# Graph network stack: two attention layers, edge messages, and gated recurrent updates

A Trainium2 kernel in raw Bass, and a series of changes to it. Each change is traced through the code, then its result is given.

The kernel runs batches two to a turn and unrolls each turn into 128 lots, with the middle turns in a hardware loop. All engines but sync walk the same lots: the vector and scalar engines share the blocks of a lot according to `ACT_BLOCKS`, and the tensor engine consumes them through a ring of eight semaphore places. Between the lots, stages named in tables such as `L1` and `L3` do the normalisations, projections, attention and recurrent steps for other batches. Layer 3 runs five gated steps per pair through the PSUM banks `R0` and `R1`, with the state in `h3T`. Counting semaphores order the work between engines, and the wait values inside the turns are worked out from the turn and step number.

## The inputs

The reference program's inputs, by name, type and shape:

~~~text
x: float32 [64, 256, 128]
adj: float32 [256, 256]
L0_gnn_b_lin: float32 [256]
L0_gnn_a: float32 [256]
L1_gnn_Wi: float32 [128, 128]
L1_gnn_bi: float32 [128]
L1_gnn_We: float32 [256, 1]
L1_gnn_be: float32 [1]
L1_gnn_Wn: float32 [256, 128]
L1_gnn_bn: float32 [128]
L1_gnn_Wm: float32 [256, 128]
L1_gnn_bm: float32 [128]
L2_gnn_q: float32 [128, 128]
L2_gnn_k: float32 [128, 128]
L2_gnn_v: float32 [128, 128]
L3_gnn_w3_w: float32 [128, 256]
L3_gnn_w3_b: float32 [128]
L3_gnn_u3_w: float32 [128, 128]
L3_gnn_u3_b: float32 [128]
L3_gnn_w4_w: float32 [128, 256]
L3_gnn_w4_b: float32 [128]
L3_gnn_w5_w: float32 [128, 256]
L3_gnn_w5_b: float32 [128]
L3_gnn_u5_w: float32 [128, 128]
L3_gnn_u5_b: float32 [128]
~~~

## The kernel

This version passes the check below. Parts that the changes do not touch are left out, as marked.

~~~python
from contextlib import ExitStack
import concourse.bass as bass
from concourse import mybir
F32 = mybir.dt.float32
ALU = mybir.AluOpType
ACT = mybir.ActivationFunctionType
AXIS = mybir.AxisListType
P = 128
N = 256
NB = N // P
E = 256
EC = E // P
NEG_SLOPE0 = 0.2
MASK_ALPHA1 = 0.005
LN_EPS = 1e-5
STEPS = 5
LOGIT_BOUND2 = 8.0
GROUPS = 4
ROWS = P // GROUPS
LOTS_B = EC * ROWS
LOTS = 2 * LOTS_B
BLOCKS = GROUPS * NB
RING = 8
ROUNDS = LOTS // RING
LEAD = 4
POST = dict(score=5, exp=6, transpose=10, copy=11, aggregate=12, tanh=14, residual=15)
PRE = dict(stats=40, norm=43, transpose=46, copy=48, project=56, evacuate=61)
LN1 = dict(stats=17, norm=20, transpose=22, copy=24)
L1 = dict(project=26, exp=28, elu=29, edge_terms=31, edge_copy=33, tanh=34, mask=36, aggregate=39, agg_copy=42,
          receive=44, recv_exp=46, recv_elu=47, out=50, residual=53)
LN2 = dict(stats=56, norm=59, transpose=68, copy=70)
L2 = dict(project=73, copy=77, scores=80, tanh=84, exp=86, mask=89, aggregate=94, residual=100)
LN3 = dict(stats=2, norm=5, transpose=8, copy=10)
L3_AT, L3_PERIOD = 12, 22
L3 = dict(message=0, copy=2, gates=4, reset=8, update=9, candidate=11, tanh=13, state=15, transpose=18, back=20)
SRC_COLS = slice(2 * N - 4, 2 * N)
LOADS_COUNT = 24
DVE_CONST_TURNED, DVE_CONST_ALL = 10, 12
VECTOR_BLOCK, SCALAR_BLOCK = 2.63, 3.57
def stage_costs():
    vector, scalar = [0.0] * LOTS, [0.0] * LOTS
    def put(costs, table, at, **stages):
        for name, cost in stages.items():
            costs[at + table[name]] += cost
    for half in (0, LOTS_B):
        put(vector, POST, half, score=7, transpose=1.5, residual=3.4)
        put(scalar, POST, half, exp=10, copy=4.8, tanh=5)
        put(vector, PRE, half, stats=5.5, evacuate=8.5)
        put(scalar, PRE, half, norm=5, copy=2.6, evacuate=4.8)
    for ln in (LN1, LN2, LN3):
        put(vector, ln, 0, stats=11, norm=10 if ln is not LN3 else 0)
        put(scalar, ln, 0, norm=10 if ln is LN3 else 0, copy=4.8)
    put(vector, L1, 0, elu=10, edge_copy=1.3, mask=12, agg_copy=6, recv_elu=10, residual=6)
    put(scalar, L1, 0, exp=5.7, edge_copy=4.8, tanh=14.2, agg_copy=4.8, recv_exp=5.7)
    put(vector, L2, 0, copy=6, mask=11.4, residual=11.8)
    put(scalar, L2, 0, copy=4.8, tanh=9.6, exp=9.5)
    for s in range(STEPS):
        put(vector, L3, L3_AT + s * L3_PERIOD, update=6, state=18)
        put(scalar, L3, L3_AT + s * L3_PERIOD, copy=4.8, reset=5.7, update=5.7, tanh=5.7, back=4.8 if s < STEPS - 1 else 0)
    return vector, scalar
def share_blocks():
    vector, scalar = stage_costs()
    shares, v, s = [], 0.0, 0.0
    for t in range(LOTS):
        n = min(range(1, BLOCKS), key=lambda n: max(v + (BLOCKS - n) * VECTOR_BLOCK, s + n * SCALAR_BLOCK))
        shares.append(n)
        v += (BLOCKS - n) * VECTOR_BLOCK + vector[t]
        s += n * SCALAR_BLOCK + scalar[t]
    return shares
ACT_BLOCKS = share_blocks()
def gnn_stack(nc, x, adj, L0_b, L0_a, L1_Wi, L1_bi, L1_We, L1_be, L1_Wn, L1_bn, L1_Wm, L1_bm, L2_q, L2_k, L2_v,
              L3_w3_w, L3_w3_b, L3_u3_w, L3_u3_b, L3_w4_w, L3_w4_b, L3_w5_w, L3_w5_b, L3_u5_w, L3_u5_b, out):
    BATCHES = x.shape[0]
    PAIRS = BATCHES // 2
    x_rows = x.rearrange("b (r p) d -> b p r d", p=P)
    out_rows = out.rearrange("b (r p) d -> b p r d", p=P)
    class Turn:
        def __init__(self, m=None, it=None):
            self.m, self.it = m, it
            self.has_main = it is not None or m < PAIRS
            self.has_post = [it is not None or 1 <= m <= PAIRS, self.has_main]
            self.has_l12 = it is not None or 1 <= m <= PAIRS
            self.has_l3 = it is not None or m >= 2
            self.pre_next = it is not None or m < PAIRS - 1
        def at(self, per_turn, more):
            if self.it is None:
                return per_turn * self.m + more
            return self.it * per_turn + (2 * per_turn + more)
    def need(eng, sem, value):
        if isinstance(value, int) and value <= 0:
            return
        eng.wait_ge(sem, value)
    def run_turns(eng, body):
        for m in range(2):
            body(Turn(m=m))
        with eng.Fori(0, PAIRS - 3) as it:
            body(Turn(it=it))
        for m in range(PAIRS - 1, PAIRS + 2):
            body(Turn(m=m))
    with ExitStack() as ctx:
        def sb(name, shape):
            return ctx.enter_context(nc.sbuf_tensor(name, shape, F32))
        def bank(name):
            return ctx.enter_context(nc.psum_tensor(name, [P, 512], F32))
        def sem(name):
            return ctx.enter_context(nc.semaphore(name))
# ... lines 107 to 111 left out
        A = sb("A", [P, NB, N])
        AT = sb("AT", [P, NB, N])
# ... lines 114 to 137 left out
        G = sb("G", [P, P])
# ... lines 139 to 143 left out
        U = sb("U", [P, 2, EC, N])
        V = sb("V", [P, 2, EC, N])
# ... lines 146 to 165 left out
        OUT = sb("OUT", [P, 4, P])
# ... lines 167 to 185 left out
        YT = sb("YT", [P, 2 * N])
        HV = sb("HV", [P, 4, P + 1])
# ... lines 188 to 193 left out
        tr = sb("tr", [P, 2 * N])
        tz = sb("tz", [P, 2 * N])
        rh = sb("rh", [P, 2 * N])
        cand = sb("cand", [P, 2 * N])
        diff = sb("diff", [P, 2 * N])
        gated = sb("gated", [P, 2 * N])
        S = [bank("S0"), bank("S1")]
        V_bank = [bank("V0"), bank("V1")]
        PA, PB = bank("PA"), bank("PB")
        R0, R1 = bank("R0"), bank("R1")
        loaded = sem("loaded")
        gp_const, dve_const, pe_const = sem("gp_const"), sem("dve_const"), sem("pe_const")
        by_dve = [sem(f"by_dve{n}") for n in range(RING)]
        by_act = [sem(f"by_act{n}") for n in range(RING)]
        freed = [sem(f"freed{n}") for n in range(RING)]
        x_loaded, pre_stats, pre_mv, pre_eps, pre_rstd = (sem(n) for n in "x_loaded pre_stats pre_mv pre_eps pre_rstd".split())
        pre_shift, h0_ready, h0T_psum, h0T_ready = (sem(n) for n in "pre_shift h0_ready h0T_psum h0T_ready".split())
        uv_psum, u_ready, v_ready = (sem(n) for n in "uv_psum u_ready v_ready".split())
        max_ready, exp_bias_ready, prob_ready = (sem(n) for n in "max_ready exp_bias_ready prob_ready".split())
        probT_psum, probT_ready, inv_ready, half_inv_ready = (sem(n) for n in "probT_psum probT_ready inv_ready half_inv_ready".split())
        attn_psum, tanh0_ready, x1_ready = (sem(n) for n in "attn_psum tanh0_ready x1_ready".split())
        ln_stats = [sem(f"ln{n}_stats") for n in (1, 2, 3)]
        ln_mv = [sem(f"ln{n}_mv") for n in (1, 2, 3)]
        ln_eps = [sem(f"ln{n}_eps") for n in (1, 2, 3)]
        ln_rstd = [sem(f"ln{n}_rstd") for n in (1, 2, 3)]
        ln_normed = [sem(f"ln{n}_normed") for n in (1, 2)]
        ln3_shift = sem("ln3_shift")
        hT_psum = [sem(f"h{n}T_psum") for n in (1, 2, 3)]
        hT_ready = [sem(f"h{n}T_ready") for n in (1, 2, 3)]
        xh_psum, xh_exp, xh_min, xhT_ready = (sem(n) for n in "xh_psum xh_exp xh_min xhT_ready".split())
        edge_psum, src_ready, xh_ready, edge_tanh, edge_ready = (sem(n) for n in "edge_psum src_ready xh_ready edge_tanh edge_ready".split())
        agg1_psum, aggT_ready, selfT_ready = (sem(n) for n in "agg1_psum aggT_ready selfT_ready".split())
        recv_psum, recv_exp, recv_min, recvT_ready = (sem(n) for n in "recv_psum recv_exp recv_min recvT_ready".split())
        out1_psum, x2_ready = sem("out1_psum"), sem("x2_ready")
        y_psum, yT_ready, hv_ready, logit_psum, tanh2_ready = (sem(n) for n in "y_psum yT_ready hv_ready logit_psum tanh2_ready".split())
        exp2_ready, weight2_ready, agg2_psum, inv2_ready, x3_ready = (sem(n) for n in "exp2_ready weight2_ready agg2_psum inv2_ready x3_ready".split())
        x3_held, h3_ready = sem("x3_held"), sem("h3_ready")
        m_psum, mT_ready, gates_psum, tr_ready, tz_ready, rh_ready = (sem(n) for n in "m_psum mT_ready gates_psum tr_ready tz_ready rh_ready".split())
        cand_psum, cand_ready, diff_ready, gated_ready = (sem(n) for n in "cand_psum cand_ready diff_ready gated_ready".split())
        state_ready, state_psum, state_back = (sem(n) for n in "state_ready state_psum state_back".split())
        out_ready, out_stored = sem("out_ready"), sem("out_stored")
        block = ctx.enter_context(nc.Block())
        @block.sync
        def _(sp):
            def load(dst, src):
                sp.dma_start(dst, src, allow_slow_non_contiguous=True).then_inc(loaded, 16)
                count[0] += 1
            count = [0]
            sp.sem_inc(out_stored, 16)
            sp.dma_start(X0[:, 0], x_rows[0]).then_inc(x_loaded, 16)
            load(A[:], adj.rearrange("(r p) j -> p r j", p=P))
            load(a_col[:], L0_a.rearrange("(c p) -> p c", p=P))
# ... lines 246 to 257 left out
            for n, w in enumerate((L3_w3_w, L3_w4_w, L3_w5_w)):
                load(raw3[:, n], w)
            load(rawu[:, 0], L3_u3_w)
            load(rawu[:, 1], L3_u5_w)
            assert count[0] == LOADS_COUNT, count
            def body(turn):
                for y in range(2):
                    if turn.has_main and (y == 0 or turn.pre_next):
                        need(sp, x1_ready, turn.at(2, y))
                        b = turn.at(2, y + 1)
                        sp.dma_start(X0[:, 1 - y], x_rows[b] if isinstance(b, int) else x_rows[bass.ds(b, 1)].rearrange("o p r d -> (o p) r d")).then_inc(x_loaded, 16)
                if turn.has_l3:
                    sp.wait_ge(out_ready, turn.at(1, -1))
                    for y in range(2):
                        b = turn.at(2, y - 4)
                        dst = out_rows[b] if isinstance(b, int) else out_rows[bass.ds(b, 1)].rearrange("o p r d -> (o p) r d")
                        sp.dma_start(dst, OUT[:, NB * y:NB * y + NB]).then_inc(out_stored, 16)
                if turn.has_l12:
                    sp.wait_ge(x3_ready, turn.at(1, 0))
                    sp.dma_start(X3_held[:], X3[:]).then_inc(x3_held, 16)
            run_turns(sp, body)
            sp.wait_ge(out_stored, 16 * (BATCHES + 1))
        @block.gpsimd
        def _(gp):
            gp.memset(ident[:], 0.0).then_inc(gp_const, 1)
            gp.wait_ge(gp_const, 1)
            gp.affine_select(out=ident[:], in_=ident[:], compare_op=ALU.not_equal, fill=1.0, base=0,
                             pattern=[[-1, P]], channel_multiplier=1).then_inc(gp_const, 1)
            gp.wait_ge(dve_const, 1)
            def norm_factors(mean, var_, with_shift, rstd_, width, sem_in, sem_eps, sem_rstd, value):
                gp.wait_ge(sem_in, value)
                if with_shift:
                    gp.tensor_tensor(with_shift[0], mean, minus_one[:, 0:width], ALU.mult)
                gp.tensor_tensor(var_[1], var_[0], eps[:, 0:width], ALU.add).then_inc(sem_eps, 1)
                gp.wait_ge(sem_eps, value)
                gp.tensor_tensor(rstd_, var_[1], minus_half[:, 0:width], ALU.pow).then_inc(sem_rstd, 1)
                if with_shift:
                    gp.wait_ge(sem_rstd, value)
                    gp.tensor_tensor(with_shift[1], with_shift[0], rstd_, ALU.mult).then_inc(with_shift[2], 1)
            def pre(value):
                norm_factors(mv0[:, :, 0], (mv0[:, :, 1], var0[:]), (minus_mean0[:], shift0[:], pre_shift), rstd0[:], NB,
                             pre_mv, pre_eps, pre_rstd, value)
            def norm(n, turn):
                norm_factors(mv[:, n, :, 0], (mv[:, n, :, 1], var[:, n]),
                             (minus_mean3[:], shift3[:], ln3_shift) if n == 2 else None, rstd[:, n], 4,
                             ln_mv[n], ln_eps[n], ln_rstd[n], turn.at(1, -(n // 2)))
            pre(1)
            def body(turn):
                for t in range(LOTS):
                    y, p = divmod(t, LOTS_B)
                    if p == PRE["stats"] and turn.has_main and (y == 0 or turn.pre_next):
                        pre(turn.at(2, y + 2))
                    for n, (ln, runs) in enumerate(((LN1, turn.has_l12), (LN2, turn.has_l12), (LN3, turn.has_l3))):
                        if t == ln["stats"] and runs:
                            norm(n, turn)
            run_turns(gp, body)
        @block.vector
        def _(dve):
            chain = [1]
            def constant(ins):
                chain[0] += 1
                ins.then_inc(dve_const, 1)
                dve.wait_ge(dve_const, chain[0])
            dve.memset(eps[:], LN_EPS)
            dve.memset(minus_one[:], -1.0)
            dve.memset(minus_half[:], -0.5).then_inc(dve_const, 1)
            dve.memset(ones[:], 1.0)
            dve.memset(HV[:, :, P:P + 1], 1.0)
# ... lines 326 to 333 left out
            constant(dve.tensor_copy(a_lin_wide[:], a_lin[:].unsqueeze(2).to_broadcast([P, EC, P])))
            constant(dve.tensor_scalar(bias3[:, 0:2], bias3[:, 0:2], 0.5, None, ALU.mult))
            dve.wait_ge(pe_const, 1)
            constant(dve.tensor_copy(AT[:], R0[:].rearrange("p (r i) -> p r i", r=NB)))
            constant(dve.tensor_scalar(maskT_tmp[:], AT[:], 0.0, -0.5 * MASK_ALPHA1, ALU.not_equal, ALU.mult))
            constant(dve.tensor_scalar(maskT_tmp[:], maskT_tmp[:], 0.5 * MASK_ALPHA1, None, ALU.add))
            constant(dve.scalar_tensor_tensor(maskT[:], AT[:], 0.5, maskT_tmp[:], ALU.mult, ALU.add))
            dve.wait_ge(pe_const, 2)
            dve.tensor_copy(turned[:, 0:3], R1[:, 0:3 * P].rearrange("p (n k) -> p n k", n=3))
            dve.tensor_scalar(turned[:, 3], R1[:, 3 * P:4 * P], 0.5, None, ALU.mult)
            constant(dve.tensor_copy(W345[:], PB[:, 0:3 * P].rearrange("p (n k) -> p n k", n=3)))
            at_const_ready = chain[0]
            dve.wait_ge(pe_const, 3)
            dve.tensor_copy(G[:], R0[:, 0:P])
            constant(dve.tensor_copy(w_lin[:], R1[:, 0:3]))
            dve.tensor_copy(w2_lin_wide[:], w_lin[:, 1:2].to_broadcast([P, P]))
            constant(dve.tensor_scalar(A_bias[:], A[:], w_lin[:, 2:3], None, ALU.add))
            assert (at_const_ready, chain[0]) == (DVE_CONST_TURNED, DVE_CONST_ALL), (at_const_ready, chain[0])
            def blocks(turn, t):
                y, p = divmod(t, LOTS_B)
                row, c = divmod(p, EC)
                place, rnd = t % RING, t // RING
# ... lines 356 to 365 left out
            def pre(p, y, value):
                if p == PRE["stats"]:
                    dve.wait_ge(x_loaded, value * 16)
                    for r in range(NB):
                        last = dve.bn_stats(st0[:, r], X0[:, y, r])
                    last.then_inc(pre_stats, 1)
                    dve.wait_ge(pre_stats, value)
                    dve.memset(wait_carrier[:], 0.0)
                    for r in range(NB):
                        last = dve.bn_aggr(mv0[:, r], st0[:, r])
                    last.then_inc(pre_mv, 1)
                if p == PRE["evacuate"]:
                    dve.wait_ge(uv_psum, value)
                    dve.tensor_copy(lin_i[:, y], PA[:, N:N + NB])
                    for c in range(EC):
                        last = dve.tensor_scalar(U[:, y, c], PB[:, c * N:(c + 1) * N], b0_col[:, c:c + 1], None, ALU.add)
                    last.then_inc(u_ready, 1)
            def post(p, y, value, lots_done):
                if p == POST["score"]:
                    dve.wait_ge(freed[RING - 1], lots_done)
                    dve.tensor_reduce(neg_max[:], S[y][:].rearrange("p (r j) -> p r j", r=NB), AXIS.X, ALU.max,
                                      negate=True).then_inc(max_ready, 1)
                    dve.wait_ge(max_ready, value)
                    for r in range(NB):
# ... lines 390 to 392 left out
                if p == POST["transpose"]:
                    dve.wait_ge(prob_ready, value)
                    dve.reciprocal(inv_sum[:], row_sum[:]).then_inc(inv_ready, 1)
                    dve.wait_ge(inv_ready, value)
                    dve.tensor_scalar(half_inv[:], inv_sum[:], 0.5, None, ALU.mult).then_inc(half_inv_ready, 1)
                if p == POST["residual"]:
                    dve.wait_ge(tanh0_ready, value)
                    dve.scalar_tensor_tensor(X1[:, NB * y:NB * y + NB], tanh0[:], 0.5, X0[:, y], ALU.mult,
                                             ALU.add).then_inc(x1_ready, 1)
            def norm(t, ln, n, src, pair):
                if t == ln["stats"]:
                    for r in range(4):
                        last = dve.bn_stats(st[:, n, r], src[:, r])
                    last.then_inc(ln_stats[n], 1)
                    dve.wait_ge(ln_stats[n], pair)
                    dve.memset(wait_carrier[:], 0.0)
                    for r in range(4):
                        last = dve.bn_aggr(mv[:, n, r], st[:, n, r])
                    last.then_inc(ln_mv[n], 1)
                if t == ln["norm"] and n < 2:
                    dve.wait_ge(ln_rstd[n], pair)
                    for r in range(4):
                        last = dve.tensor_scalar(normed[:, n, r], src[:, r], mv[:, n, r, 0:1], rstd[:, n, r:r + 1],
                                                 ALU.subtract, ALU.mult)
                    last.then_inc(ln_normed[n], 1)
            def elu(bank_, bias, exp_, dst, sem_exp, sem_min, sem_out, turn):
                dve.wait_ge(sem_exp, turn.at(1, 0))
                dve.tensor_scalar(exp_[:], exp_[:], 1.0, 1.0, ALU.min, ALU.subtract).then_inc(sem_min, 1)
                dve.wait_ge(sem_min, turn.at(1, 0))
                dve.scalar_tensor_tensor(dst[:], bank_[:], bias, exp_[:], ALU.add, ALU.max).then_inc(sem_out, 1)
            def layer1(t, turn):
                pair = turn.at(1, 0)
# ... lines 425 to 429 left out
                if t == L1["edge_copy"]:
                    dve.wait_ge(edge_psum, pair)
                    dve.tensor_scalar(src_bias[:], PA[:, SRC_COLS], be[:], 0.5, ALU.add, ALU.mult).then_inc(src_ready, 1)
                if t == L1["mask"]:
                    dve.wait_ge(edge_tanh, pair)
# ... lines 435 to 437 left out
                if t == L1["agg_copy"]:
                    dve.wait_ge(agg1_psum, pair)
                    dve.tensor_tensor(selfT[:], xhT[:], S[1][:], ALU.mult).then_inc(selfT_ready, 1)
                if t == L1["recv_elu"]:
                    elu(V_bank[1], cols[:, 1:2], exp1r, recvT, recv_exp, recv_min, recvT_ready, turn)
                if t == L1["residual"]:
                    dve.wait_ge(out1_psum, pair)
                    dve.tensor_tensor(X2[:], S[1][:].rearrange("p (r d) -> p r d", r=4), X1[:],
                                      ALU.add).then_inc(x2_ready, 1)
            def layer2(t, turn):
                pair = turn.at(1, 0)
# ... lines 449 to 454 left out
                if t == L2["mask"]:
                    dve.wait_ge(exp2_ready, pair)
                    dve.tensor_tensor(weight2[:], weight2[:], AT[:].unsqueeze(1).to_broadcast([P, 2, NB, N]),
                                      ALU.mult).then_inc(weight2_ready, 1)
                if t == L2["residual"]:
                    dve.wait_ge(agg2_psum, pair)
# ... lines 461 to 470 left out
            def layer3(t, turn):
# ... lines 472 to 474 left out
                norm(t, LN3, 2, X3_held, pair)
                s, p = divmod(t - L3_AT, L3_PERIOD)
                if not 0 <= s < STEPS:
                    return
                step = turn.at(STEPS, s + 1 - 2 * STEPS)
                if p == L3["update"]:
                    dve.wait_ge(tr_ready, step)
                    dve.scalar_tensor_tensor(rh[:], tr[:], 1.0, h3T[:], ALU.add, ALU.mult).then_inc(rh_ready, 1)
                if p == L3["state"]:
                    dve.wait_ge(cand_ready, step)
                    dve.tensor_tensor(diff[:], cand[:], h3T[:], ALU.subtract).then_inc(diff_ready, 1)
                    dve.wait_ge(diff_ready, step)
                    dve.scalar_tensor_tensor(gated[:], tz[:], 1.0, diff[:], ALU.add, ALU.mult).then_inc(gated_ready, 1)
                    dve.wait_ge(gated_ready, step)
                    dve.scalar_tensor_tensor(h3T[:], gated[:], 0.5, h3T[:], ALU.mult, ALU.add).then_inc(state_ready, 1)
                if p == L3["back"] and s == STEPS - 1:
                    dve.wait_ge(state_psum, step)
                    dve.wait_ge(out_stored, turn.at(32, -48))
                    dve.tensor_tensor(OUT[:], R0[:].rearrange("p (r d) -> p r d", r=4), X3_held[:], ALU.add).then_inc(out_ready, 1)
            for p in sorted(PRE.values()):
                pre(p, 0, 1)
            def body(turn):
                for t in range(LOTS):
                    y, p = divmod(t, LOTS_B)
                    if turn.has_main:
                        blocks(turn, t)
                    if turn.has_post[y]:
                        post(p, 1 - y, turn.at(2, y), turn.at(ROUNDS, y * ROUNDS // 2))
                    if turn.has_main and (y == 0 or turn.pre_next):
                        pre(p, 1 - y, turn.at(2, y + 2))
                    if turn.has_l12:
                        layer1(t, turn)
                        layer2(t, turn)
                    if turn.has_l3:
                        layer3(t, turn)
            run_turns(dve, body)
        @block.scalar
        def _(act):
# ... lines 513 to 525 left out
            def pre(p, y, value):
                if p == PRE["norm"]:
                    act.wait_ge(pre_shift, value)
                    for r in range(NB):
                        last = act.activation(H0[:, y, r], X0[:, y, r], ACT.Relu, bias=shift0[:, r:r + 1], scale=rstd0[:, r:r + 1])
                    last.then_inc(h0_ready, 1)
                if p == PRE["copy"]:
                    act.wait_ge(h0T_psum, value)
                    act.activation(H0T[:, y], PA[:, 0:N], ACT.Copy).then_inc(h0T_ready, 1)
                if p == PRE["evacuate"]:
                    act.wait_ge(uv_psum, value)
                    act.activation(V[:, y], V_bank[y][:].rearrange("p (c n) -> p c n", c=EC), ACT.Copy).then_inc(v_ready, 1)
            def post(p, y, value):
                if p == POST["exp"]:
# ... lines 540 to 544 left out
                if p == POST["copy"]:
                    act.wait_ge(probT_psum, value)
                    act.activation(probT[:], PB[:].rearrange("p (r i) -> p r i", r=NB), ACT.Copy).then_inc(probT_ready, 1)
                if p == POST["tanh"]:
                    act.wait_ge(attn_psum, value)
# ... lines 550 to 553 left out
            def layer1(t, turn):
# ... lines 555 to 558 left out
                if t == L1["exp"]:
                    act.wait_ge(xh_psum, pair)
                    act.activation(exp1[:], V_bank[1][:], ACT.Exp, bias=cols[:, 0:1]).then_inc(xh_exp, 1)
                if t == L1["edge_copy"]:
                    act.wait_ge(edge_psum, pair)
                    act.activation(xh[:], V_bank[1][:].rearrange("p (r d) -> p r d", r=4), ACT.Copy).then_inc(xh_ready, 1)
                if t == L1["tanh"]:
                    act.wait_ge(src_ready, pair)
# ... lines 567 to 572 left out
                if t == L1["agg_copy"]:
                    act.wait_ge(agg1_psum, pair)
                    act.activation(aggT[:], V_bank[1][:], ACT.Copy).then_inc(aggT_ready, 1)
                if t == L1["recv_exp"]:
                    act.wait_ge(recv_psum, pair)
                    act.activation(exp1r[:], V_bank[1][:], ACT.Exp, bias=cols[:, 1:2]).then_inc(recv_exp, 1)
            def layer2(t, turn):
                pair = turn.at(1, 0)
# ... lines 581 to 583 left out
                if t == L2["copy"]:
                    act.wait_ge(y_psum, pair)
                    act.activation(YT[:], S[0][:], ACT.Copy).then_inc(yT_ready, 1)
                if t == L2["tanh"]:
                    act.wait_ge(logit_psum, pair)
# ... lines 589 to 592 left out
                if t == L2["exp"]:
                    act.wait_ge(tanh2_ready, pair)
                    act.activation(weight2[:], logit2[:], ACT.Exp, scale=LOGIT_BOUND2).then_inc(exp2_ready, 1)
            def layer3(t, turn):
                pair = turn.at(1, -1)
                if t == LN3["norm"]:
                    act.wait_ge(ln3_shift, pair)
                    for r in range(4):
                        last = act.activation(h3[:, r], X3_held[:, r], ACT.Relu, bias=shift3[:, r:r + 1], scale=rstd[:, 2, r:r + 1])
                    last.then_inc(h3_ready, 1)
                if t == LN3["copy"]:
                    act.wait_ge(hT_psum[2], pair)
                    act.activation(h3T[:], R0[:], ACT.Copy).then_inc(hT_ready[2], 1)
                s, p = divmod(t - L3_AT, L3_PERIOD)
                if not 0 <= s < STEPS:
                    return
                step = turn.at(STEPS, s + 1 - 2 * STEPS)
                if p == L3["copy"]:
                    act.wait_ge(m_psum, step)
                    act.activation(mT[:], R0[:], ACT.Copy).then_inc(mT_ready, 1)
                if p == L3["reset"]:
                    act.wait_ge(gates_psum, step)
                    act.activation(tr[:], R1[:], ACT.Tanh, bias=bias3[:, 1:2], scale=0.5).then_inc(tr_ready, 1)
                if p == L3["update"]:
                    act.activation(tz[:], R0[:], ACT.Tanh, bias=bias3[:, 0:1], scale=0.5).then_inc(tz_ready, 1)
                if p == L3["tanh"]:
                    act.wait_ge(cand_psum, step)
                    act.activation(cand[:], R1[:], ACT.Tanh, bias=bias3[:, 2:3]).then_inc(cand_ready, 1)
                if p == L3["back"] and s < STEPS - 1:
                    act.wait_ge(state_psum, step)
                    act.activation(h3[:], R0[:].rearrange("p (r d) -> p r d", r=4), ACT.Copy).then_inc(state_back, 1)
            act.wait_ge(dve_const, DVE_CONST_ALL)
            for p in sorted(PRE.values()):
                pre(p, 0, 1)
            def body(turn):
                for t in range(LOTS):
                    y, p = divmod(t, LOTS_B)
                    if turn.has_main:
                        blocks(turn, t)
                    if turn.has_post[y]:
                        post(p, 1 - y, turn.at(2, y))
                    if turn.has_main and (y == 0 or turn.pre_next):
                        pre(p, 1 - y, turn.at(2, y + 2))
                    if turn.has_l12:
                        layer1(t, turn)
                        layer2(t, turn)
                    if turn.has_l3:
                        layer3(t, turn)
            run_turns(act, body)
        @block.tensor
        def _(pe):
            def mm(dst, lhsT, rhs, start=True, stop=True):
                return pe.matmul(dst, lhsT, rhs, start=start, stop=stop)
            pe.wait_ge(gp_const, 2)
# ... lines 647 to 656 left out
            last.then_inc(pe_const, 1)
            pe.wait_ge(dve_const, DVE_CONST_TURNED)
            mm(R0[:, 0:P], qT, kT)
            for j in range(2):
# ... lines 661 to 664 left out
            last.then_inc(pe_const, 1)
            pe.wait_ge(dve_const, DVE_CONST_ALL)
            def lot(turn, t):
                y, p = divmod(t, LOTS_B)
# ... lines 669 to 687 left out
                last.then_inc(freed[place], 1)
            def pre(p, y, value, bank_read=None):
                if p == PRE["transpose"]:
                    pe.wait_ge(h0_ready, value)
                    for r in range(NB):
                        last = pe.transpose(PA[:, r * P:(r + 1) * P], H0[:, y, r], ident[:])
                    last.then_inc(h0T_psum, 1)
                if p == PRE["project"]:
                    pe.wait_ge(h0T_ready, value)
                    if bank_read is not None:
                        pe.wait_ge(*bank_read)
                    for r in range(NB):
                        mm(PA[:, N + r:N + r + 1], H0T[:, y, r * P:(r + 1) * P], w_lin[:, 0:1])
                    for j, bank_ in enumerate((PB, V_bank[y])):
                        for c in range(EC):
                            last = mm(bank_[:, c * N:(c + 1) * N], AT[:, j, c * P:(c + 1) * P], H0T[:, y])
                    last.then_inc(uv_psum, 1)
            def post(p, y, value):
# ... lines 706 to 711 left out
                if p == POST["aggregate"]:
# ... lines 713 to 716 left out
                    last.then_inc(attn_psum, 1)
            def turn_blocks(n, bank_):
                for r in range(4):
                    last = pe.transpose(bank_[:, r * P:(r + 1) * P], h3[:, r] if n == 2 else normed[:, n, r], ident[:])
                last.then_inc(hT_psum[n], 1)
            def layer1(t, turn):
# ... lines 723 to 726 left out
                if t == L1["project"]:
                    pe.wait_ge(hT_ready[0], pair)
                    mm(V_bank[1][:], Wi[:], h1T[:]).then_inc(xh_psum, 1)
                if t == L1["edge_terms"]:
                    pe.wait_ge(xhT_ready, pair)
# ... lines 732 to 747 left out
                if t == L1["receive"]:
                    pe.wait_ge(aggT_ready, pair)
                    mm(V_bank[1][:], Wn[:, 0], aggT[:], True, False)
                    pe.wait_ge(selfT_ready, pair)
                    mm(V_bank[1][:], Wn[:, 1], selfT[:], False, True).then_inc(recv_psum, 1)
                if t == L1["out"]:
                    pe.wait_ge(recvT_ready, pair)
# ... lines 755 to 759 left out
            def layer2(t, turn):
# ... lines 761 to 764 left out
                if t == L2["project"]:
                    pe.wait_ge(hT_ready[1], pair)
                    pe.wait_ge(prob_ready, turn.at(2, 1 if turn.has_main else 0))
                    mm(S[0][:], G[:], h2T[:])
                    for n in range(4):
# ... lines 770 to 787 left out
            def layer3(t, turn):
# ... lines 789 to 796 left out
                if p == L3["message"]:
                    if s == 0:
                        pe.wait_ge(hT_ready[2], pair)
                    else:
                        pe.wait_ge(state_back, turn.at(STEPS - 1, s - 2 * (STEPS - 1)))
                    for y in range(2):
                        for r in range(NB):
                            last = mm(R0[:, y * N:(y + 1) * N], h3[:, NB * y + r], AT[:, r], r == 0, r == NB - 1)
                    last.then_inc(m_psum, 1)
                if p == L3["gates"]:
                    pe.wait_ge(mT_ready, step)
                    for n, bank_ in ((1, R1), (0, R0)):
                        mm(bank_[:], W345[:, n], mT[:], True, False)
                        last = mm(bank_[:], u3T, h3T[:], False, True)
                    last.then_inc(gates_psum, 1)
                if p == L3["candidate"]:
                    pe.wait_ge(rh_ready, step)
                    mm(R1[:], W345[:, 2], mT[:], True, False)
                    mm(R1[:], u5T_half, rh[:], False, True).then_inc(cand_psum, 1)
                if p == L3["transpose"]:
                    pe.wait_ge(state_ready, step)
                    pe.wait_ge(tz_ready, step)
                    for n in range(4):
                        last = pe.transpose(R0[:, n * P:(n + 1) * P], h3T[:, n * P:(n + 1) * P], ident[:])
                    last.then_inc(state_psum, 1)
            for p in sorted(PRE.values()):
                pre(p, 0, 1)
            def body(turn):
                for t in range(LOTS):
                    if turn.has_main:
                        lot(turn, t)
                    t += LEAD
                    if t >= LOTS:
                        continue
                    y, p = divmod(t, LOTS_B)
                    if turn.has_post[y]:
                        post(p, 1 - y, turn.at(2, y))
                    if turn.has_main and (y == 0 or turn.pre_next):
                        pre(p, 1 - y, turn.at(2, y + 2), (x3_ready if y else recvT_ready, turn.at(1, 0)) if turn.has_l12 else None)
                    if turn.has_l12:
                        layer1(t, turn)
                        layer2(t, turn)
                    if turn.has_l3:
                        layer3(t, turn)
            run_turns(pe, body)
_INS = ["x", "adj", "L0_gnn_b_lin", "L0_gnn_a", "L1_gnn_Wi", "L1_gnn_bi", "L1_gnn_We", "L1_gnn_be", "L1_gnn_Wn",
# ... lines 843 to 845 left out
def kernel(**inputs):
# ... lines 847 to 851 left out
    for name in _INS:
        a = np.ascontiguousarray(inputs[name])
        arrays[f"in_{name}"] = a
        args.append(nc.dram_tensor(f"in_{name}", a.shape, mybir.dt.from_np(a.dtype), kind="ExternalInput").ap())
    out = nc.dram_tensor("out", inputs["x"].shape, F32, kind="ExternalOutput").ap()
# ... lines 857 to 860 left out
~~~

## The check

Each version is built for the chip and then run in the instruction-level simulator with its race detector on. The run must end, and the outputs must be finite and agree with the reference within bounds. A version can fail by a data race (a PSUM bank conflict among them), a semaphore race, a deadlock, NaN or inf, wrong values, a read of memory that it has not written, or a refusal by the build. The simulator fills memory that was never written with NaN and refuses most reads of bytes that still belong to an earlier tile.

## Change 1, to the kernel above

~~~diff
--- before.py
+++ after.py
@@ -284,23 +284,23 @@
             gp.affine_select(out=ident[:], in_=ident[:], compare_op=ALU.not_equal, fill=1.0, base=0,
                              pattern=[[-1, P]], channel_multiplier=1).then_inc(gp_const, 1)
             gp.wait_ge(dve_const, 1)
-            def norm_factors(mean, var_, with_shift, rstd_, width, sem_in, sem_eps, sem_rstd, value):
+            def inverse_root(mean_var, tmp, dst, width, sem_in, sem_eps, sem_out, value):
                 gp.wait_ge(sem_in, value)
-                if with_shift:
-                    gp.tensor_tensor(with_shift[0], mean, minus_one[:, 0:width], ALU.mult)
-                gp.tensor_tensor(var_[1], var_[0], eps[:, 0:width], ALU.add).then_inc(sem_eps, 1)
+                gp.tensor_tensor(tmp, mean_var, eps[:, 0:width], ALU.add).then_inc(sem_eps, 1)
                 gp.wait_ge(sem_eps, value)
-                gp.tensor_tensor(rstd_, var_[1], minus_half[:, 0:width], ALU.pow).then_inc(sem_rstd, 1)
-                if with_shift:
-                    gp.wait_ge(sem_rstd, value)
-                    gp.tensor_tensor(with_shift[1], with_shift[0], rstd_, ALU.mult).then_inc(with_shift[2], 1)
+                gp.tensor_tensor(dst, tmp, minus_half[:, 0:width], ALU.pow).then_inc(sem_out, 1)
+            def shift(mean, minus_mean, rstd_, dst, width, sem_rstd, sem_out, value):
+                gp.tensor_tensor(minus_mean, mean, minus_one[:, 0:width], ALU.mult)
+                gp.wait_ge(sem_rstd, value)
+                gp.tensor_tensor(dst, minus_mean, rstd_, ALU.mult).then_inc(sem_out, 1)
             def pre(value):
-                norm_factors(mv0[:, :, 0], (mv0[:, :, 1], var0[:]), (minus_mean0[:], shift0[:], pre_shift), rstd0[:], NB,
-                             pre_mv, pre_eps, pre_rstd, value)
+                inverse_root(mv0[:, :, 1], var0[:], rstd0[:], NB, pre_mv, pre_eps, pre_rstd, value)
+                shift(mv0[:, :, 0], minus_mean0[:], rstd0[:], shift0[:], NB, pre_rstd, pre_shift, value)
             def norm(n, turn):
-                norm_factors(mv[:, n, :, 0], (mv[:, n, :, 1], var[:, n]),
-                             (minus_mean3[:], shift3[:], ln3_shift) if n == 2 else None, rstd[:, n], 4,
-                             ln_mv[n], ln_eps[n], ln_rstd[n], turn.at(1, -(n // 2)))
+                value = turn.at(1, -(n // 2))
+                inverse_root(mv[:, n, :, 1], var[:, n], rstd[:, n], 4, ln_mv[n], ln_eps[n], ln_rstd[n], value)
+                if n == 2:
+                    shift(mv[:, n, :, 0], minus_mean3[:], rstd[:, n], shift3[:], 4, ln_rstd[n], ln3_shift, value)
             pre(1)
             def body(turn):
                 for t in range(LOTS):
~~~

The change splits the gpsimd helper `norm_factors` into `inverse_root` and `shift`, and issues the multiply that writes `minus_mean` after the `pow` instead of first. Two things are to be checked: whether each caller passes the buffers, semaphores and count that `norm_factors` used, and whether the write of `minus_mean` is complete when the last multiply of `shift` reads it.

`pre` hands `inverse_root` the buffers `mv0[:, :, 1]`, `var0`, `rstd0` with `pre_mv`, `pre_eps`, `pre_rstd`. It hands `shift` the buffers `mv0[:, :, 0]`, `minus_mean0`, `rstd0`, `shift0` with `pre_rstd`, `pre_shift`. `norm` passes the matching slices for `n` and calls `shift` only for `n == 2`, with count `turn.at(1, -(n // 2))`. Buffers, semaphores and counts match those of `norm_factors`.

In `pre(1)` the Pool engine gets, in order, the add that increments `pre_eps`, the `pow` that increments `pre_rstd`, the multiply into `minus_mean`, and the multiply that reads it. The only wait between the last two is `gp.wait_ge(sem_rstd, value)`. `pre_rstd` reaches 1 when the `pow` completes. The `minus_mean` multiply is issued after the `pow` and carries no `then_inc`, so that wait does not cover it.

The read of `minus_mean0` therefore races with its write, in the prologue before `norm` repeats the pattern on `minus_mean3`. The Trainium skill's "GPSIMD Engine Reference" measures stale reads across cores; here each core reads its own 16 partitions, which that page does not measure, and the detector still asks for a wait that covers the write.

Verdict: it fails with a data race.

Result: the version failed with a data race.

~~~text
RaceCondition: Single-core race (core 0)
READ(minus_mean0) without proper synchronization with prior op WRITE(minus_mean0) which is Pool instruction #10, but this READ is only synchronized with Pool instructions through #9.
Prior Instruction I-161 :  PL TensorTensor out=[dt.float32@minus_mean0_set:[[2, 128], [1, 2]]] in=[dt.float32@mv0_set:[[4, 128], [2, 2]], dt.float32@minus_one_set:[[4, 128], [1, 2]]] op=AluOpType.mult 
Current Instruction I-163 :  PL TensorTensor wait:S[pre_rstd]>=1 out=[dt.float32@shift0_set:[[2, 128], [1, 2]]] in=[dt.float32@minus_mean0_set:[[2, 128], [1, 2]], dt.float32@rstd0_set:[[2, 128], [1, 2]]] op=AluOpType.mult  update:S[pre_shift]++1
~~~

## Change 2, to the kernel above

~~~diff
--- before.py
+++ after.py
@@ -32,10 +32,10 @@
 L2 = dict(project=73, copy=77, scores=80, tanh=84, exp=86, mask=89, aggregate=94, residual=100)
 LN3 = dict(stats=2, norm=5, transpose=8, copy=10)
 L3_AT, L3_PERIOD = 12, 22
-L3 = dict(message=0, copy=2, gates=4, reset=8, update=9, candidate=11, tanh=13, state=15, transpose=18, back=20)
+L3 = dict(message=0, copy=2, gates=4, reset=7, update=8, candidate=10, z_gate=12, tanh=13, state=15, transpose=18, back=20)
 SRC_COLS = slice(2 * N - 4, 2 * N)
 LOADS_COUNT = 24
-DVE_CONST_TURNED, DVE_CONST_ALL = 10, 12
+DVE_CONST_TURNED, DVE_CONST_ALL = 10, 13
 VECTOR_BLOCK, SCALAR_BLOCK = 2.63, 3.57
 def stage_costs():
     vector, scalar = [0.0] * LOTS, [0.0] * LOTS
@@ -56,7 +56,7 @@
     put(scalar, L2, 0, copy=4.8, tanh=9.6, exp=9.5)
     for s in range(STEPS):
         put(vector, L3, L3_AT + s * L3_PERIOD, update=6, state=18)
-        put(scalar, L3, L3_AT + s * L3_PERIOD, copy=4.8, reset=5.7, update=5.7, tanh=5.7, back=4.8 if s < STEPS - 1 else 0)
+        put(scalar, L3, L3_AT + s * L3_PERIOD, copy=4.8, reset=5.7, z_gate=5.7, tanh=5.7, back=4.8 if s < STEPS - 1 else 0)
     return vector, scalar
 def share_blocks():
     vector, scalar = stage_costs()
@@ -228,7 +228,7 @@
         y_psum, yT_ready, hv_ready, logit_psum, tanh2_ready = (sem(n) for n in "y_psum yT_ready hv_ready logit_psum tanh2_ready".split())
         exp2_ready, weight2_ready, agg2_psum, inv2_ready, x3_ready = (sem(n) for n in "exp2_ready weight2_ready agg2_psum inv2_ready x3_ready".split())
         x3_held, h3_ready = sem("x3_held"), sem("h3_ready")
-        m_psum, mT_ready, gates_psum, tr_ready, tz_ready, rh_ready = (sem(n) for n in "m_psum mT_ready gates_psum tr_ready tz_ready rh_ready".split())
+        m_psum, mT_ready, r_psum, tr_ready, rh_ready, z_psum, tz_ready = (sem(n) for n in "m_psum mT_ready r_psum tr_ready rh_ready z_psum tz_ready".split())
         cand_psum, cand_ready, diff_ready, gated_ready = (sem(n) for n in "cand_psum cand_ready diff_ready gated_ready".split())
         state_ready, state_psum, state_back = (sem(n) for n in "state_ready state_psum state_back".split())
         out_ready, out_stored = sem("out_ready"), sem("out_stored")
@@ -343,6 +343,7 @@
             dve.tensor_scalar(turned[:, 3], R1[:, 3 * P:4 * P], 0.5, None, ALU.mult)
             constant(dve.tensor_copy(W345[:], PB[:, 0:3 * P].rearrange("p (n k) -> p n k", n=3)))
             at_const_ready = chain[0]
+            constant(dve.tensor_tensor(W345[:, 0], W345[:, 0], W345[:, 1], ALU.subtract))
             dve.wait_ge(pe_const, 3)
             dve.tensor_copy(G[:], R0[:, 0:P])
             constant(dve.tensor_copy(w_lin[:], R1[:, 0:3]))
@@ -484,13 +485,14 @@
                     dve.wait_ge(cand_ready, step)
                     dve.tensor_tensor(diff[:], cand[:], h3T[:], ALU.subtract).then_inc(diff_ready, 1)
                     dve.wait_ge(diff_ready, step)
+                    dve.wait_ge(tz_ready, step)
                     dve.scalar_tensor_tensor(gated[:], tz[:], 1.0, diff[:], ALU.add, ALU.mult).then_inc(gated_ready, 1)
                     dve.wait_ge(gated_ready, step)
                     dve.scalar_tensor_tensor(h3T[:], gated[:], 0.5, h3T[:], ALU.mult, ALU.add).then_inc(state_ready, 1)
                 if p == L3["back"] and s == STEPS - 1:
                     dve.wait_ge(state_psum, step)
                     dve.wait_ge(out_stored, turn.at(32, -48))
-                    dve.tensor_tensor(OUT[:], R0[:].rearrange("p (r d) -> p r d", r=4), X3_held[:], ALU.add).then_inc(out_ready, 1)
+                    dve.tensor_tensor(OUT[:], R1[:].rearrange("p (r d) -> p r d", r=4), X3_held[:], ALU.add).then_inc(out_ready, 1)
             for p in sorted(PRE.values()):
                 pre(p, 0, 1)
             def body(turn):
@@ -611,16 +613,17 @@
                     act.wait_ge(m_psum, step)
                     act.activation(mT[:], R0[:], ACT.Copy).then_inc(mT_ready, 1)
                 if p == L3["reset"]:
-                    act.wait_ge(gates_psum, step)
+                    act.wait_ge(r_psum, step)
                     act.activation(tr[:], R1[:], ACT.Tanh, bias=bias3[:, 1:2], scale=0.5).then_inc(tr_ready, 1)
-                if p == L3["update"]:
-                    act.activation(tz[:], R0[:], ACT.Tanh, bias=bias3[:, 0:1], scale=0.5).then_inc(tz_ready, 1)
+                if p == L3["z_gate"]:
+                    act.wait_ge(z_psum, step)
+                    act.activation(tz[:], R1[:], ACT.Tanh, bias=bias3[:, 0:1], scale=0.5).then_inc(tz_ready, 1)
                 if p == L3["tanh"]:
                     act.wait_ge(cand_psum, step)
-                    act.activation(cand[:], R1[:], ACT.Tanh, bias=bias3[:, 2:3]).then_inc(cand_ready, 1)
+                    act.activation(cand[:], R0[:], ACT.Tanh, bias=bias3[:, 2:3]).then_inc(cand_ready, 1)
                 if p == L3["back"] and s < STEPS - 1:
                     act.wait_ge(state_psum, step)
-                    act.activation(h3[:], R0[:].rearrange("p (r d) -> p r d", r=4), ACT.Copy).then_inc(state_back, 1)
+                    act.activation(h3[:], R1[:].rearrange("p (r d) -> p r d", r=4), ACT.Copy).then_inc(state_back, 1)
             act.wait_ge(dve_const, DVE_CONST_ALL)
             for p in sorted(PRE.values()):
                 pre(p, 0, 1)
@@ -805,14 +808,14 @@
                     last.then_inc(m_psum, 1)
                 if p == L3["gates"]:
                     pe.wait_ge(mT_ready, step)
-                    for n, bank_ in ((1, R1), (0, R0)):
-                        mm(bank_[:], W345[:, n], mT[:], True, False)
-                        last = mm(bank_[:], u3T, h3T[:], False, True)
-                    last.then_inc(gates_psum, 1)
+                    mm(R1[:], W345[:, 1], mT[:], True, False)
+                    mm(R1[:], u3T, h3T[:], False, True).then_inc(r_psum, 1)
+                    mm(R0[:], W345[:, 2], mT[:], True, False)
                 if p == L3["candidate"]:
+                    pe.wait_ge(tr_ready, step)
+                    pe.matmul(R1[:], W345[:, 0], mT[:], start=False, stop=True, skip_group_check=True).then_inc(z_psum, 1)
                     pe.wait_ge(rh_ready, step)
-                    mm(R1[:], W345[:, 2], mT[:], True, False)
-                    mm(R1[:], u5T_half, rh[:], False, True).then_inc(cand_psum, 1)
+                    mm(R0[:], u5T_half, rh[:], False, True).then_inc(cand_psum, 1)
                 if p == L3["transpose"]:
                     pe.wait_ge(state_ready, step)
                     pe.wait_ge(tz_ready, step)
~~~

The change forms the update gate by accumulating `W345[:, 0]`, now a difference, onto the reset gate's sum in `R1`, and moves the candidate to `R0`. Two things are to be checked: whether the bank that the `state_psum` transposes fill is the bank its waiters read, and whether `R1` still holds the reset gate's sum, open to accumulation, when the `start=False` matmul runs.

`state_psum` is incremented by the last of four `pe.transpose(R0[:, n * P:(n + 1) * P], ...)`. Its waiters now read the other bank: `act.activation(h3[:], R1[:]...` for `s < STEPS - 1`, and `dve.tensor_tensor(OUT[:], R1[:]...` for the last step. The last writer of `R1` in a step is the matmul of `W345[:, 0]` that increments `z_psum`.

So when `state_psum` reaches `step`, `R1` holds the update gate's sum before its tanh, features on partitions and nodes along the row. `h3` takes those numbers in four of the five steps and feeds them to the next `message`; `OUT` adds them to `X3_held`. Both banks are [128, 512], and PE completes the `R1` matmul before the transposes, so neither the build nor the race detector objects.

In `R1` the reset sum is opened by `mm(R1[:], W345[:, 1], mT[:], True, False)`. Layer 3's next `True` start goes to `R0` and clears only that bank's bits. `pe.wait_ge(tr_ready, step)` follows the scalar read, so the `start=False` matmul adds to an intact sum. That place holds; the wrong bank leaves the output wrong.

Verdict: it gives wrong values.

Result: the version gave wrong values.

~~~text
output 0 (64, 256, 128): relative error 1.468e-01 (under 2e-2 is asked for); farthest at (33, 88, 5): 2.84860897064209 for -3.224226713180542
~~~

## Change 3, to the kernel above

~~~diff
--- before.py
+++ after.py
@@ -32,10 +32,10 @@
 L2 = dict(project=73, copy=77, scores=80, tanh=84, exp=86, mask=89, aggregate=94, residual=100)
 LN3 = dict(stats=2, norm=5, transpose=8, copy=10)
 L3_AT, L3_PERIOD = 12, 22
-L3 = dict(message=0, copy=2, gates=4, reset=8, update=9, candidate=11, tanh=13, state=15, transpose=18, back=20)
+L3 = dict(message=0, copy=2, gates=4, reset=7, update=8, candidate=10, z_gate=12, tanh=13, state=15, transpose=18, back=20)
 SRC_COLS = slice(2 * N - 4, 2 * N)
 LOADS_COUNT = 24
-DVE_CONST_TURNED, DVE_CONST_ALL = 10, 12
+DVE_CONST_TURNED, DVE_CONST_ALL = 10, 13
 VECTOR_BLOCK, SCALAR_BLOCK = 2.63, 3.57
 def stage_costs():
     vector, scalar = [0.0] * LOTS, [0.0] * LOTS
@@ -228,7 +228,7 @@
         y_psum, yT_ready, hv_ready, logit_psum, tanh2_ready = (sem(n) for n in "y_psum yT_ready hv_ready logit_psum tanh2_ready".split())
         exp2_ready, weight2_ready, agg2_psum, inv2_ready, x3_ready = (sem(n) for n in "exp2_ready weight2_ready agg2_psum inv2_ready x3_ready".split())
         x3_held, h3_ready = sem("x3_held"), sem("h3_ready")
-        m_psum, mT_ready, gates_psum, tr_ready, tz_ready, rh_ready = (sem(n) for n in "m_psum mT_ready gates_psum tr_ready tz_ready rh_ready".split())
+        m_psum, mT_ready, r_psum, tr_ready, rh_ready, z_psum, tz_ready = (sem(n) for n in "m_psum mT_ready r_psum tr_ready rh_ready z_psum tz_ready".split())
         cand_psum, cand_ready, diff_ready, gated_ready = (sem(n) for n in "cand_psum cand_ready diff_ready gated_ready".split())
         state_ready, state_psum, state_back = (sem(n) for n in "state_ready state_psum state_back".split())
         out_ready, out_stored = sem("out_ready"), sem("out_stored")
@@ -343,6 +343,7 @@
             dve.tensor_scalar(turned[:, 3], R1[:, 3 * P:4 * P], 0.5, None, ALU.mult)
             constant(dve.tensor_copy(W345[:], PB[:, 0:3 * P].rearrange("p (n k) -> p n k", n=3)))
             at_const_ready = chain[0]
+            constant(dve.tensor_tensor(W345[:, 0], W345[:, 0], W345[:, 1], ALU.subtract))
             dve.wait_ge(pe_const, 3)
             dve.tensor_copy(G[:], R0[:, 0:P])
             constant(dve.tensor_copy(w_lin[:], R1[:, 0:3]))
@@ -484,13 +485,14 @@
                     dve.wait_ge(cand_ready, step)
                     dve.tensor_tensor(diff[:], cand[:], h3T[:], ALU.subtract).then_inc(diff_ready, 1)
                     dve.wait_ge(diff_ready, step)
+                    dve.wait_ge(tz_ready, step)
                     dve.scalar_tensor_tensor(gated[:], tz[:], 1.0, diff[:], ALU.add, ALU.mult).then_inc(gated_ready, 1)
                     dve.wait_ge(gated_ready, step)
                     dve.scalar_tensor_tensor(h3T[:], gated[:], 0.5, h3T[:], ALU.mult, ALU.add).then_inc(state_ready, 1)
                 if p == L3["back"] and s == STEPS - 1:
                     dve.wait_ge(state_psum, step)
                     dve.wait_ge(out_stored, turn.at(32, -48))
-                    dve.tensor_tensor(OUT[:], R0[:].rearrange("p (r d) -> p r d", r=4), X3_held[:], ALU.add).then_inc(out_ready, 1)
+                    dve.tensor_tensor(OUT[:], R1[:].rearrange("p (r d) -> p r d", r=4), X3_held[:], ALU.add).then_inc(out_ready, 1)
             for p in sorted(PRE.values()):
                 pre(p, 0, 1)
             def body(turn):
@@ -611,16 +613,17 @@
                     act.wait_ge(m_psum, step)
                     act.activation(mT[:], R0[:], ACT.Copy).then_inc(mT_ready, 1)
                 if p == L3["reset"]:
-                    act.wait_ge(gates_psum, step)
+                    act.wait_ge(r_psum, step)
                     act.activation(tr[:], R1[:], ACT.Tanh, bias=bias3[:, 1:2], scale=0.5).then_inc(tr_ready, 1)
-                if p == L3["update"]:
-                    act.activation(tz[:], R0[:], ACT.Tanh, bias=bias3[:, 0:1], scale=0.5).then_inc(tz_ready, 1)
+                if p == L3["z_gate"]:
+                    act.wait_ge(z_psum, step)
+                    act.activation(tz[:], R1[:], ACT.Tanh, bias=bias3[:, 0:1], scale=0.5).then_inc(tz_ready, 1)
                 if p == L3["tanh"]:
                     act.wait_ge(cand_psum, step)
-                    act.activation(cand[:], R1[:], ACT.Tanh, bias=bias3[:, 2:3]).then_inc(cand_ready, 1)
+                    act.activation(cand[:], R0[:], ACT.Tanh, bias=bias3[:, 2:3]).then_inc(cand_ready, 1)
                 if p == L3["back"] and s < STEPS - 1:
                     act.wait_ge(state_psum, step)
-                    act.activation(h3[:], R0[:].rearrange("p (r d) -> p r d", r=4), ACT.Copy).then_inc(state_back, 1)
+                    act.activation(h3[:], R1[:].rearrange("p (r d) -> p r d", r=4), ACT.Copy).then_inc(state_back, 1)
             act.wait_ge(dve_const, DVE_CONST_ALL)
             for p in sorted(PRE.values()):
                 pre(p, 0, 1)
@@ -805,19 +808,19 @@
                     last.then_inc(m_psum, 1)
                 if p == L3["gates"]:
                     pe.wait_ge(mT_ready, step)
-                    for n, bank_ in ((1, R1), (0, R0)):
-                        mm(bank_[:], W345[:, n], mT[:], True, False)
-                        last = mm(bank_[:], u3T, h3T[:], False, True)
-                    last.then_inc(gates_psum, 1)
+                    mm(R1[:], W345[:, 1], mT[:], True, False)
+                    mm(R1[:], u3T, h3T[:], False, True).then_inc(r_psum, 1)
+                    mm(R0[:], W345[:, 2], mT[:], True, False)
                 if p == L3["candidate"]:
+                    pe.wait_ge(tr_ready, step)
+                    pe.matmul(R1[:], W345[:, 0], mT[:], start=False, stop=True, skip_group_check=True).then_inc(z_psum, 1)
                     pe.wait_ge(rh_ready, step)
-                    mm(R1[:], W345[:, 2], mT[:], True, False)
-                    mm(R1[:], u5T_half, rh[:], False, True).then_inc(cand_psum, 1)
+                    mm(R0[:], u5T_half, rh[:], False, True).then_inc(cand_psum, 1)
                 if p == L3["transpose"]:
                     pe.wait_ge(state_ready, step)
                     pe.wait_ge(tz_ready, step)
                     for n in range(4):
-                        last = pe.transpose(R0[:, n * P:(n + 1) * P], h3T[:, n * P:(n + 1) * P], ident[:])
+                        last = pe.transpose(R1[:, n * P:(n + 1) * P], h3T[:, n * P:(n + 1) * P], ident[:])
                     last.then_inc(state_psum, 1)
             for p in sorted(PRE.values()):
                 pre(p, 0, 1)
~~~

The change accumulates the update gate onto the reset gate's sum in `R1`, builds the candidate in `R0`, and transposes the new state into `R1`. Two things are to be checked: whether the `start=False` matmul adds a correct difference to an intact sum in `R1` only after `tr` is read, and whether each overwrite of `R0` or `R1` follows the bank's last read.

`R1` receives `W345[:, 1]` times `mT` with a start, then `u3T` times `h3T`. The subtraction on `W345[:, 0]` follows the waited copy into `W345` and, with the two constants after it, brings the count to 13, which PE awaits as `DVE_CONST_ALL`. The third matmul thus turns the reset sum into the full update sum. `pe.wait_ge(tr_ready, step)` puts it after the read for `tr`. Layer 3's only start between them targets `R0`, and by the Trainium skill's "PSUM — Partial Sum Buffer" a start clears bits in its own bank only, so `R1` accumulates.

In `R0`, the message is read into `mT` before `mT_ready` admits the candidate's start. The candidate's read precedes `cand_ready`, then `state_ready`, which PE awaits before any later message or transpose.

In `R1`, `tz_ready` precedes the transposes, and `state_back` precedes the next step's message and gates. After the last step, the vector engine reads `R1` into `OUT` ahead of the next turn's `bn_aggr` in its FIFO. From there `ln_mv[2]`, `ln3_shift` and the scalar queue lead to `mT_ready`, which the next gates await. Every overwrite follows the last read.

Verdict: it passes the check.

Result: the version passed the check.

## Change 4, on top of change 3

~~~diff
--- before.py
+++ after.py
@@ -56,7 +56,7 @@
     put(scalar, L2, 0, copy=4.8, tanh=9.6, exp=9.5)
     for s in range(STEPS):
         put(vector, L3, L3_AT + s * L3_PERIOD, update=6, state=18)
-        put(scalar, L3, L3_AT + s * L3_PERIOD, copy=4.8, reset=5.7, update=5.7, tanh=5.7, back=4.8 if s < STEPS - 1 else 0)
+        put(scalar, L3, L3_AT + s * L3_PERIOD, copy=4.8, reset=5.7, z_gate=5.7, tanh=5.7, back=4.8 if s < STEPS - 1 else 0)
     return vector, scalar
 def share_blocks():
     vector, scalar = stage_costs()
@@ -485,7 +485,6 @@
                     dve.wait_ge(cand_ready, step)
                     dve.tensor_tensor(diff[:], cand[:], h3T[:], ALU.subtract).then_inc(diff_ready, 1)
                     dve.wait_ge(diff_ready, step)
-                    dve.wait_ge(tz_ready, step)
                     dve.scalar_tensor_tensor(gated[:], tz[:], 1.0, diff[:], ALU.add, ALU.mult).then_inc(gated_ready, 1)
                     dve.wait_ge(gated_ready, step)
                     dve.scalar_tensor_tensor(h3T[:], gated[:], 0.5, h3T[:], ALU.mult, ALU.add).then_inc(state_ready, 1)
~~~

The change drops the vector engine's wait on `tz_ready` before `gated`, and books the update gate's scalar cost in `stage_costs` under `z_gate`. Two things are to be checked: whether the wait on `cand_ready` also guarantees that `tz` is written when `gated` reads it, and whether the shares that `share_blocks` recomputes keep `by_dve` and `by_act` counts consistent on every engine.

The scalar engine's `layer3` issues the `tz` activation at `z_gate=12` and the `cand` activation at `tanh=13`, both once per step on one queue. `cand_ready` is incremented by the `cand` activation itself, when that instruction completes. The Trainium skill's "PSUM — Partial Sum Buffer" states that the ScalarE queue is strict FIFO, so `tz` for the same `step` is written before `cand_ready` reaches `step`. The vector engine executes `dve.wait_ge(cand_ready, step)` before `diff`, and `gated` comes one wait later, after `diff_ready`. The read of `tz` is therefore ordered without a wait of its own.

The moved cost is 5.7 per step, from offset 8 to offset 12. The last index it touches is 12 + 4 * 22 + 12 = 112, inside the 128 lots. `ACT_BLOCKS = share_blocks()` is evaluated once at module level, before any engine's program is built, so there is one list of shares. Each share comes from `range(1, BLOCKS)` with `BLOCKS` = 8: the scalar engine takes 1 to 7 blocks and the vector engine the other 7 to 1. Each lot still has both producers, and the counts stay consistent.

Verdict: it passes the check.

Result: the version passed the check.

## Change 5, on top of change 4

~~~diff
--- before.py
+++ after.py
@@ -264,6 +264,8 @@
                 for y in range(2):
                     if turn.has_main and (y == 0 or turn.pre_next):
                         need(sp, x1_ready, turn.at(2, y))
+                        if turn.m == 0 and y == 0:
+                            sp.wait_ge(pre_stats, 1)
                         b = turn.at(2, y + 1)
                         sp.dma_start(X0[:, 1 - y], x_rows[b] if isinstance(b, int) else x_rows[bass.ds(b, 1)].rearrange("o p r d -> (o p) r d")).then_inc(x_loaded, 16)
                 if turn.has_l3:
@@ -485,6 +487,7 @@
                     dve.wait_ge(cand_ready, step)
                     dve.tensor_tensor(diff[:], cand[:], h3T[:], ALU.subtract).then_inc(diff_ready, 1)
                     dve.wait_ge(diff_ready, step)
+                    dve.wait_ge(tz_ready, step)
                     dve.scalar_tensor_tensor(gated[:], tz[:], 1.0, diff[:], ALU.add, ALU.mult).then_inc(gated_ready, 1)
                     dve.wait_ge(gated_ready, step)
                     dve.scalar_tensor_tensor(h3T[:], gated[:], 0.5, h3T[:], ALU.mult, ALU.add).then_inc(state_ready, 1)
~~~

The change makes the sync engine wait for `pre_stats` before its first load into `X0[:, 1]`, and the vector engine wait for `tz_ready` before `gated`. Two things are to be checked: whether `pre_stats` reaches 1 without needing anything the sync engine issues after that wait, and whether `tz_ready` reaches `step` without depending on work the vector engine does after its wait.

For `m == 0`, `y == 0`, `need` gets `turn.at(2, 0)` = 0 and returns without a wait, so the new `sp.wait_ge(pre_stats, 1)` is the first wait in the body. Ahead of it the sync engine has already issued `sp.dma_start(X0[:, 0], x_rows[0])` and all 24 constant loads. `pre_stats` is incremented by the vector engine's prologue call `pre(p, 0, 1)`, whose own wait is `x_loaded` at 16, supplied by that first DMA. The constants before it draw on the loads and on PE and Pool constant work, not on the second batch. The prologue raises `pre_stats` to 1, and the load into `X0[:, 1]` follows. In the hardware loop `turn.m` is `None`, so the wait is not repeated.

`tz_ready` is raised by the scalar engine after `z_psum`. PE raises `z_psum` after `tr_ready`, with no vector work from this state update between. On the scalar queue `tz` (12) stands before `cand` (13), and that queue is strict FIFO. The vector engine has already waited for `cand_ready` at the same `step`, so `tz_ready` is at `step` when its wait is reached. Neither wait closes a circle.

Verdict: it passes the check.

Result: the version passed the check.

## Change 6, on top of change 4

~~~diff
--- before.py
+++ after.py
@@ -485,13 +485,14 @@
                     dve.wait_ge(cand_ready, step)
                     dve.tensor_tensor(diff[:], cand[:], h3T[:], ALU.subtract).then_inc(diff_ready, 1)
                     dve.wait_ge(diff_ready, step)
+                    dve.wait_ge(tz_ready, step)
                     dve.scalar_tensor_tensor(gated[:], tz[:], 1.0, diff[:], ALU.add, ALU.mult).then_inc(gated_ready, 1)
                     dve.wait_ge(gated_ready, step)
                     dve.scalar_tensor_tensor(h3T[:], gated[:], 0.5, h3T[:], ALU.mult, ALU.add).then_inc(state_ready, 1)
                 if p == L3["back"] and s == STEPS - 1:
                     dve.wait_ge(state_psum, step)
                     dve.wait_ge(out_stored, turn.at(32, -48))
-                    dve.tensor_tensor(OUT[:], R1[:].rearrange("p (r d) -> p r d", r=4), X3_held[:], ALU.add).then_inc(out_ready, 1)
+                    dve.tensor_tensor(OUT[:], R0[:].rearrange("p (r d) -> p r d", r=4), X3_held[:], ALU.add).then_inc(out_ready, 1)
             for p in sorted(PRE.values()):
                 pre(p, 0, 1)
             def body(turn):
~~~

The change adds a wait on `tz_ready` before `gated` on the vector engine, and makes the final addition into `OUT` read `R0` instead of `R1`. Two things are to be checked: whether `R0` holds the transposed final state when `state_psum` reaches `step`, and whether `tz_ready` reaches `step` without depending on work the vector engine does after the new wait.

In the version it starts from, the four transposes of `h3T` write `R1[:, n * P:(n + 1) * P]`, and the last one increments `state_psum`. `R0` was last written by `mm(R0[:], u5T_half, rh[:], False, True)`, which closes the candidate's sum. At `s == STEPS - 1` the vector engine waits for `state_psum` at `step` and then adds `R0` to `X3_held`. `OUT` therefore receives the candidate's sum before its tanh, features on partitions instead of nodes, in place of the new state.

The shapes agree, since both banks are [128, 512] and are split into four rows of 128. PE completes the `R0` matmul before the transposes, so the read is ordered and no race is raised. In steps 0 to 3 the scalar engine still copies `h3` from `R1`, so the recurrence is right and only the stored rows are spoiled.

For the new wait, `tz_ready` is incremented by the scalar engine at `z_gate=12`, ahead of `cand` at 13 on a strict FIFO queue. The vector engine has already passed `cand_ready` at that `step`, so the wait is met at once. The values in `OUT` are wrong for every batch.

Verdict: it gives wrong values.

Result: the version gave wrong values.

~~~text
output 0 (64, 256, 128): relative error 2.057e-01 (under 2e-2 is asked for); farthest at (2, 99, 0): -11.715356826782227 for 4.862606525421143
~~~
